# A change to a kernel

A Trainium2 kernel in raw Bass. Each change is traced through the code before it is run; then its result is given, and at the end why.

## The inputs

From the reference program:

~~~python
kernel_name = 'mk_seq_postln_d2_jaxref_r8_99eb1a'
~~~

The reference program's inputs, by name, type and shape:

~~~text
L0_attn_x: float32 [2, 1024, 128]
L0_attn_Wq: float32 [512, 128]
L0_attn_Wk: float32 [512, 128]
L0_attn_Wv: float32 [1024, 128]
L0_attn_Wg: float32 [1024, 128]
L0_attn_Wo: float32 [128, 1024]
L0_attn_gn_weight: float32 [1024]
L0_attn_gn_bias: float32 [1024]
L0_ffn_norm1_w: float32 [128]
L0_ffn_norm2_w: float32 [128]
L0_ffn_Wq: float32 [128, 128]
L0_ffn_Wdkv: float32 [64, 128]
L0_ffn_Wuk: float32 [128, 64]
L0_ffn_Wuv: float32 [128, 64]
L0_ffn_Wo: float32 [128, 128]
L0_ffn_ln_g: float32 [64]
L0_ffn_ln_b: float32 [64]
L0_ffn_gate_w: float32 [4, 128]
L0_ffn_gate_b: float32 [4]
L0_ffn_W1: float32 [4, 512, 128]
L0_ffn_b1: float32 [4, 512]
L0_ffn_W2: float32 [4, 128, 512]
L0_ffn_b2: float32 [4, 128]
L1_attn_Wq: float32 [128, 128]
L1_attn_bq: float32 [128]
L1_attn_Wk: float32 [128, 128]
L1_attn_bk: float32 [128]
L1_attn_Wv: float32 [128, 128]
L1_attn_bv: float32 [128]
L1_attn_Wo: float32 [128, 128]
L1_ffn_weight: float32 [128, 128]
~~~

## The kernel

This version passes the check below. Parts that the changes do not touch are left out, as marked.

~~~python
from contextlib import ExitStack
from itertools import accumulate
import concourse.bass as bass
from concourse import mybir
import numpy as np
F32 = mybir.dt.float32
BF16 = mybir.dt.bfloat16
I32 = mybir.dt.int32
U32 = mybir.dt.uint32
ALU = mybir.AluOpType
ACT = mybir.ActivationFunctionType
AX = mybir.AxisListType
P = 128
B, T = 2, 1024
NT = T // P
NTILE = B * NT
RH, RD, RV = 8, 64, 128
AH, AD = 16, 8
HG = 4
NG = AH // HG
NS = 3
VROWS, VW = 32, AD + 1
KV = 64
NE, HID = 4, 512
EM = HID // P
PARTS = 3
HALF = 64
Q_OF, K_OF = (0, 0, 0, 1, 1, 1, 2), (0, 1, 2, 0, 1, 2, 0)
NPROD = len(Q_OF)
SROWS = NPROD * AD
MROWS = SROWS + PARTS
EROWS = MROWS + 2
RSQRT_SEED = float(0x5F3759DF)
MASKED = -1e30
NEG = -1e9
QSCALE = AD ** -0.5
C = 512
QT = C // P
MAXIMA = HG * QT
O_LAG, N_LAG, Y_LAG = 2, 4, 6
SORTED = NT + NE - 1
W1S = 4
PROBS = 3
def as_bf16(a):
    u = np.ascontiguousarray(a, dtype=np.float32).view(np.uint32)
    half = ((u + 0x7FFF + ((u >> 16) & 1)) >> 16).astype(np.uint16)
    return np.ascontiguousarray(half).view(np.float32)
def constants():
# ... lines 49 to 77 left out
    c["c_kcos"] = np.tile(cos8, (AH, 1)).astype(f)
    c["c_ksin"] = np.tile(sin8, (AH, 1)).astype(f)
# ... lines 80 to 106 left out
def swap_halves(w):
    return w.reshape(AH, 2, AD // 2, -1)[:, ::-1].reshape(AH * AD, -1)
# ... lines 109 to 143 left out
class Arena:
    def __init__(self, tensor, words):
        self.tensor, self.words, self.at, self.most = tensor, words, 0, 0
    def tile(self, *shape, dtype=F32, rows=P):
# ... lines 148 to 153 left out
        if dtype != F32:
            a = a.bitcast(dtype)
        if len(shape) == 1:
            return a
        names = " ".join("abcde"[:len(shape)])
        sizes = {k: s for k, s in zip("abcde", shape)}
        return a.rearrange(f"p ({names}) -> p {names}", **sizes)
def build(nc, d, out, phases=5):
    ctx = ExitStack()
    with ctx:
        words = 52000
        A = Arena(ctx.enter_context(nc.sbuf_tensor("arena", [P, words], F32)), words)
        PS = ctx.enter_context(nc.psum_tensor("banks", [P, 8, 512], F32))
        def sem(name):
            return ctx.enter_context(nc.semaphore(name))
        def bank(b):
            return PS[:, b, :]
        def pair(q):
            return PS[:, 2 * q:2 * q + 2, :].rearrange("p b n -> p (b n)")
        q_dram = nc.dram_tensor("q_products", [2, B, P, NPROD, T], BF16, kind="Internal").ap()
        k_dram = nc.dram_tensor("k_products", [2, B, P, NPROD, T], BF16, kind="Internal").ap()
        xs_dram = [nc.dram_tensor(f"sorted_rows_{b}", [SORTED * P, P + 1], F32, kind="Internal").ap() for b in range(B)]
        ys_dram = [nc.dram_tensor(f"expert_rows_{b}", [T + SORTED * P, P], F32, kind="Internal").ap() for b in range(B)]
        X = A.tile(NTILE, P)
        ident = A.tile(P)
        masks = A.tile(12, P, dtype=BF16)
        identb = masks[:, 9, :]
        stats = A.tile(NTILE, 6)
        mv = A.tile(NTILE, 2)
        newt = A.tile(2, 16)
        rstd = A.tile(16)
        epst = A.tile(2)
        sq = A.tile(P)
        xss, xrr, shift = A.tile(NTILE), A.tile(NTILE), A.tile(NTILE)
        U = A.tile(NTILE, P)
        common_end = A.at
        wqk, wv, wg = A.tile(2 * RH * RD), A.tile(RH * RV), A.tile(RH * RV)
        wo = A.tile(RH, P)
        gn = A.tile(2, RH)
        decay, gchunk = A.tile(RH * P), A.tile(4 * P)
        rcos, rsin = A.tile(NT, RD // 2), A.tile(NT, RD // 2)
        gq, gk = A.tile(RH), A.tile(RH)
        stacks_at = A.at
        XT = A.tile(NTILE, P)
        rc, rs = A.tile(2 * RH * RD), A.tile(2 * RH * RD)
        rot = [A.tile(2 * RH * RD) for _ in range(2)]
        outputs_at = A.at
        qd = [A.tile(RH * RD) for _ in range(2)]
        kd = [A.tile(RH * RD) for _ in range(2)]
        qkT = A.tile(8, P)
        vv = [A.tile(RH, P) for _ in range(2)]
        sm = A.tile(RH, P)
        state = [A.tile(4 * P) for _ in range(2)]
        stdec = A.tile(4 * P)
        oc = [A.tile(RH, P) for _ in range(2)]
        wmean, gvar, grs, gnt = A.tile(RH), A.tile(RH), A.tile(RH), A.tile(2, RH)
        osq = A.tile(RH, P)
        on = A.tile(RH, P)
        sig = A.tile(RH, P)
        ga = A.tile(RH, P)
        uu = A.tile(RH, P)
        retention_end = A.at
        V = A.tile(B, NT, AH, VW)
        mx = [A.tile(2, MAXIMA) for _ in range(2)]
        nm1, nm2 = A.tile(P, rows=MAXIMA), A.tile(P, rows=MAXIMA)
        nmp = [A.tile(PARTS, P, dtype=BF16, rows=MAXIMA) for _ in range(2)]
        pick_at = A.at
        kq = [[A.tile(C) for _ in range(2)] for _ in range(2)]
        hn_at = A.at
        rem = [[A.tile(C) for _ in range(2)] for _ in range(2)]
        parts = [[A.tile(PARTS, C, dtype=BF16) for _ in range(2)] for _ in range(2)]
        lst, lmv = A.tile(QT, 6), [A.tile(QT, 2) for _ in range(2)]
        lvar, lrs, ltmp = ([A.tile(QT) for _ in range(2)] for _ in range(3))
        latent_at = A.at
        wq2, wuk2 = A.tile(2, P), A.tile(2, P, rows=KV)
        wdkv, wuv = A.tile(KV), A.tile(P, rows=KV)
        norms, lnp = A.tile(2), A.tile(2, rows=KV)
        latent_end = A.at
        wout, token, bqs = A.tile(P), A.tile(NT), A.tile(1)
        table_at = A.at
        tab_cos, tab_sin = A.tile(T), A.tile(T)
        group_at = A.at
        hn_, hT = [A.tile(QT, P) for _ in range(2)], [A.tile(C) for _ in range(2)]
        lat, latT = [A.tile(QT, KV) for _ in range(2)], [A.tile(C, rows=KV) for _ in range(2)]
        raw = [[A.tile(C) for _ in range(2)] for _ in range(2)]
        group_end = A.at
        A.at = common_end
        Pr = [A.tile(HG, C) for _ in range(PROBS)]
        assert A.at <= stacks_at
        A.at = stacks_at
        slots = [(A.tile(2, 2, C, dtype=BF16), A.tile(2, T, dtype=BF16)) for _ in range(NS)]
        Qs, Ks = zip(*slots[1:], slots[0])
        assert A.at <= outputs_at
        A.at = outputs_at
        tw, twp, twn = A.tile(P), A.tile(P), A.tile(P)
        tsum, tsc, thalf = A.tile(1), A.tile(1), A.tile(1)
        ones = A.tile(P)
        t_xT = A.tile(NTILE, P)
        osb = A.tile(2, 512)
        rden = A.tile(NT // 2, HG)
        On = A.tile(NT, P)
        OT = A.tile(T)
        h2T, yg = A.tile(T), A.tile(NT, P)
        b2, w2 = A.tile(NE * P), A.tile(NE * EM, P)
        assert A.at <= retention_end
        A.at = table_at
        w1 = [A.tile(HID) for _ in range(W1S)]
        assert A.at <= group_at
        A.at = group_at
        xs, hsT, hid = A.tile(SORTED, P + 1), A.tile(SORTED * P), [A.tile(HID) for _ in range(2)]
        hn = A.tile(NT, P + 1)
        assert A.at <= group_end
        A.at = latent_at
        wqkv, bqk, bv = A.tile(3, P), A.tile(2), A.tile(P)
        gate, enorm = A.tile(NE), A.tile(2)
        assert A.at <= latent_end
        A.at = pick_at
        b1, gateb, steps = A.tile(NE * EM), A.tile(NE), A.tile(NT + SORTED + 1)
        logit, hot, top, left = A.tile(NT, NE), A.tile(NT, NE), A.tile(NT), A.tile(NT)
        hotb = A.tile(NT + 1, NE, dtype=BF16)
        rank, over, need, start = A.tile(NT, NE), A.tile(NE, NT), A.tile(NE), A.tile(NE)
        slot_f, slot_i = A.tile(NT), A.tile(NT, dtype=U32)
        past, whose = A.tile(SORTED + 1, NE - 1), A.tile(SORTED + 1)
        A.at += -A.at % 4
        whose_i = A.tile(2, SORTED + 1, dtype=I32)
        b1_of, pick1 = A.tile(SORTED + 1, EM), A.tile(SORTED + 1, EM)
        assert A.at <= hn_at
        hT1 = [OT[:, c * C:(c + 1) * C] for c in range(2)]
        load = {k: sem("load_" + k) for k in ("x_first", "wqk", "x", "qk", "rest", "gv", "wo", "mask")}
        dve_step, pool_step, act_step = sem("dve_step"), sem("pool_step"), sem("act_step")
        xT_done, xT_copied = sem("xT_done"), sem("xT_copied")
        qk_done, rot_muls, rot_ready = sem("qk_done"), sem("rot_muls"), sem("rot_ready")
        k_rotated, k_first, idle_ready = sem("k_rotated"), sem("k_first"), sem("idle_ready")
        v_done, v_copied = sem("v_done"), sem("v_copied")
# ... lines 288 to 292 left out
        o_rstd, o_normed = sem("o_rstd"), sem("o_normed")
        g_done, g_silu = sem("g_done"), sem("g_silu")
        onT_done, onT_affine, u_ready = sem("onT_done"), sem("onT_affine"), sem("u_ready")
        y_done, y_added = sem("y_done"), sem("y_added")
        ln_rstd, ln_done = sem("ln_rstd"), sem("ln_done")
        stored = sem("stored")
# ... lines 299 to 303 left out
        lat_statted, lat_rooted, lat_ready = sem("lat_statted"), sem("lat_rooted"), sem("lat_ready")
        use_full, use_emptied = sem("bank7_full"), sem("bank7_emptied")
        part_stored = [[sem(f"{w}_parts_stored_{c}") for c in range(2)] for w in "qk"]
        PART_DMAS = (3, 3)
# ... lines 308 to 310 left out
        def chain(eng, s):
            def link(ins):
                counts[s.name] = counts.get(s.name, 0) + 1
                ins.then_inc(s, 1)
                eng.wait_ge(s, counts[s.name])
            return link
        def rsqrt(eng, link, y, v, tmp):
            link(eng.tensor_scalar(y.bitcast(I32), v.bitcast(I32), -0.5, RSQRT_SEED, ALU.mult, ALU.add))
            for k in range(3):
                link(eng.scalar_tensor_tensor(out=tmp, in0=y, scalar=-0.5, in1=y, op0=ALU.mult, op1=ALU.mult))
                link(eng.tensor_tensor(tmp, tmp, v, ALU.mult))
                ins = eng.scalar_tensor_tensor(out=y, in0=tmp, scalar=1.5, in1=y, op0=ALU.add, op1=ALU.mult)
                if k < 2:
                    link(ins)
            return ins
        def root_of(eng, link, y, v, tmp):
            link(eng.tensor_tensor(y, v, epst[:, 1:2].to_broadcast(list(v.shape)), ALU.pow))
            link(eng.tensor_tensor(tmp, y, y, ALU.mult))
            link(eng.tensor_tensor(tmp, tmp, v, ALU.mult))
            link(eng.tensor_scalar(tmp, tmp, -0.5, 1.5, ALU.mult, ALU.add))
            return eng.tensor_tensor(y, y, tmp, ALU.mult)
        def heads(a, n=RH):
            return a.rearrange("p (h v) -> p h v", h=n)
        def spread(a, n, w):
            return a.unsqueeze(2).to_broadcast([P, n, w])
        def statistics(v_, link, lo, hi):
            for i in range(lo, hi):
                ins = v_.bn_stats(stats[:, i, :], X[:, i, :])
            link(ins)
            for i in range(lo, hi):
                ins = v_.bn_aggr(mv[:, i, :], stats[:, i, :])
            link(ins)
        def parted(eng, kind, m):
            if m >= 0:
                eng.wait_ge(pj[kind], m + 1)
        def ready(e, s, n):
            if n >= 1:
                e.wait_ge(s, n)
        def stored_wait(eng, w, i):
            if i >= 2:
                eng.wait_ge(part_stored[w][i % 2], 16 * PART_DMAS[w] * (i // 2))
        def first_of(m):
            return NT - 1 + QT * m
        USES = {(first_of(m) + i // 2, i % 2): (kind, m) for m in range(2)
                for i, kind in enumerate("T A Q S L K KS V".split())}
        USE = {at: i for i, at in enumerate(sorted(USES))}
        def norm1_rooted(link, m):
            g_ = nc.gpsimd
            t = slice(QT * m, QT * (m + 1))
            link(g_.tensor_tensor(xss[:, t], newt[:, 1, t], newt[:, 1, t], ALU.mult))
            link(g_.tensor_tensor(xss[:, t], xss[:, t], mv[:, t, 1], ALU.mult))
            link(g_.tensor_scalar(xss[:, t], xss[:, t], 1e-6, None, ALU.add))
            return root_of(g_, link, xrr[:, t], xss[:, t], newt[:, 0, t])
        def norm1_scaled(m):
            for i in range(QT * m, QT * (m + 1)):
                ins = nc.vector.tensor_scalar(X[:, i, :], X[:, i, :], mv[:, i, 0:1], newt[:, 1, i:i + 1],
                                              ALU.subtract, ALU.mult)
            return ins
        def norm1_made(m):
            for i in range(QT * m, QT * (m + 1)):
                ins = nc.scalar.activation(hn_[m % 2][:, i % QT, :], X[:, i, :], ACT.Copy, scale=xrr[:, i:i + 1])
            return ins
        def latents_rooted(link, m):
            g_, c = nc.gpsimd, m % 2
            link(g_.tensor_scalar(lvar[c], lmv[c][:, :, 1], 1e-5, None, ALU.add))
            return root_of(g_, link, lrs[c], lvar[c], ltmp[c])
        def rotated(link, w, m):
            g_ = nc.gpsimd
            cols = slice(m % 2 * C, (m % 2 + 1) * C)
            link(g_.tensor_tensor(raw[w][0], raw[w][0], tab_cos[:, cols], ALU.mult))
            link(g_.tensor_tensor(raw[w][1], raw[w][1], tab_sin[:, cols], ALU.mult))
            return g_.tensor_tensor(kq[w][m % 2], raw[w][0], raw[w][1], ALU.add)
        def latents_statted(link, m):
            v_, c = nc.vector, m % 2
            for t in range(QT):
                ins = v_.bn_stats(lst[:, t, :], lat[c][:, t, :])
            link(ins)
            for t in range(QT):
                ins = v_.bn_aggr(lmv[c][:, t, :], lst[:, t, :])
            return ins
        def latents_scaled(m):
            c = m % 2
            for t in range(QT):
                ins = nc.vector.tensor_scalar(lat[c][:, t, :], lat[c][:, t, :], lmv[c][:, t, 0:1], lrs[c][:, t:t + 1],
                                              ALU.subtract, ALU.mult)
            return ins
        def gate_product(pe, i):
            for s in range(RH):
                ins = nc.tensor.matmul(bank(s // 4)[:, (s % 4) * P:(s % 4 + 1) * P],
                                       wg[:, s * P:(s + 1) * P], XT[:, i, :], start=True, stop=True)
            ins.then_inc(g_done, 1)
        def project_out(pe, i):
            pe.wait_ge(u_ready, i + 1)
            ready(pe, y_added, i)
            ready(pe, use_emptied, sum(at <= (i + 2, 1) for at in USES))
            for s in range(RH):
                ins = nc.tensor.matmul(bank(7)[:, 0:P], uu[:, s, :], wo[:, s, :],
                                       start=(s == 0), stop=(s == RH - 1))
            ins.then_inc(y_done, 1)
        def turn_normed(pe, i):
            pe.wait_ge(o_normed, i + 1)
            pe.wait_ge(sc_masked, min(i + 2, NTILE))
            for s in range(RH):
                ins = nc.tensor.transpose(bank(4 + s // 4)[:, (s % 4) * P:(s % 4 + 1) * P], on[:, s, :], ident)
            ins.then_inc(onT_done, 1)
        def keep_output(act, i):
            act.wait_ge(o_done, i + 1)
            ready(act, o_normed, i - 1)
            nc.scalar.activation(oc[i % 2].rearrange("p s t -> p (s t)"), pair(1), ACT.Copy).then_inc(o_kept, 1)
            act.wait_ge(o_kept, i + 1)
            ready(act, var_summed, i)
            nc.scalar.activation(osq, oc[i % 2], ACT.Square).then_inc(o_squared, 1)
        def affine(act, i):
            act.wait_ge(onT_done, i + 1)
            ready(act, u_ready, i)
            for s in range(RH):
                ins = nc.scalar.activation(ga[:, s, :], bank(4 + s // 4)[:, (s % 4) * P:(s % 4 + 1) * P],
                                           ACT.Identity, scale=gn[:, 0, s:s + 1], bias=gn[:, 1, s:s + 1])
            ins.then_inc(onT_affine, 1)
        def open_gate(act, i):
            act.wait_ge(g_done, i + 1)
            ready(act, u_ready, i)
            nc.scalar.activation(sig.rearrange("p s t -> p (s t)"), pair(0), ACT.Silu).then_inc(g_silu, 1)
        def sum_squares(dve, i):
            dve.wait_ge(o_squared, i + 1)
            ready(dve, o_rstd, i)
            nc.vector.tensor_reduce(gvar, osq, AX.X, ALU.add).then_inc(var_summed, 1)
        def gated(dve, i):
            dve.wait_ge(onT_affine, i + 1)
            dve.wait_ge(g_silu, i + 1)
            ready(dve, y_done, i)
            nc.vector.tensor_tensor(uu, ga, sig, ALU.mult).then_inc(u_ready, 1)
        def normalise(dve, i):
            dve.wait_ge(o_rstd, i + 1)
            ready(dve, onT_done, i)
            nc.vector.tensor_tensor(on, oc[i % 2], spread(grs, RH, P), ALU.mult).then_inc(o_normed, 1)
        def add_output(dve, link, i):
            v_ = nc.vector
            dve.wait_ge(y_done, i + 1)
            v_.tensor_tensor(X[:, i, :], bank(7)[:, 0:P], X[:, i, :], ALU.add).then_inc(y_added, 1)
            dve.wait_ge(y_added, i + 1)
            link(v_.bn_stats(stats[:, i, :], X[:, i, :]))
            link(v_.bn_aggr(mv[:, i, :], stats[:, i, :]))
        def group_root(pool, link, i):
            g_ = nc.gpsimd
            pool.wait_ge(var_summed, i + 1)
            link(g_.tensor_scalar(gvar, gvar, 1.0 / RV, 1e-5, ALU.mult, ALU.add))
            ready(pool, o_normed, i)
            root_of(g_, link, grs, gvar, gnt[:, 0, :]).then_inc(o_rstd, 1)
        def part0(w, m):
            return nc.scalar.activation(parts[w][m % 2][:, 0, :], kq[w][m % 2], ACT.Copy)
        def remainder(e_, w, m):
            return e_.tensor_tensor(rem[w][m % 2], kq[w][m % 2], parts[w][m % 2][:, 0, :], ALU.subtract)
        def part1(w, m):
            return nc.scalar.activation(parts[w][m % 2][:, 1, :], rem[w][m % 2], ACT.Copy)
        def part2(e_, w, m):
            return e_.tensor_tensor(parts[w][m % 2][:, 2, :], rem[w][m % 2], parts[w][m % 2][:, 1, :], ALU.subtract)
        block = ctx.enter_context(nc.Block())
        @block.sync
        def _(sp):
            sp.dma_start(ident, d["c_ident"]).then_inc(load["x_first"], 16)
            x_in = d["x"].rearrange("(n p) d -> p n d", p=P)
            sp.dma_start(X[:, 0:4, :], x_in[:, 0:4, :]).then_inc(load["x_first"], 16)
            sp.dma_start(wqk, d["r_wqk"]).then_inc(load["wqk"], 16)
            sp.dma_start(rcos, d["c_rcos"]).then_inc(load["qk"], 16)
            sp.dma_start(rsin, d["c_rsin"]).then_inc(load["qk"], 16)
            sp.dma_start(gq, d["c_gq"]).then_inc(load["qk"], 16)
            sp.dma_start(gk, d["c_gk"]).then_inc(load["qk"], 16)
            sp.dma_start(X[:, 4:, :], x_in[:, 4:, :]).then_inc(load["x"], 16)
            sp.dma_start(wv, d["r_wv"]).then_inc(load["gv"], 16)
            sp.dma_start(wg, d["r_wg"]).then_inc(load["gv"], 16)
            sp.dma_start(decay, d["c_decay"].rearrange("p s t -> p (s t)")).then_inc(load["rest"], 16)
            sp.dma_start(gchunk, d["c_gchunk"].rearrange("p s t -> p (s t)")).then_inc(load["rest"], 16)
            sp.dma_start(wo, d["r_wo"]).then_inc(load["wo"], 16)
            sp.dma_start(gn, d["r_gn"]).then_inc(load["wo"], 16)
            sp.dma_start(masks.rearrange("p m q -> p (m q)").bitcast(F32), d["c_mask"].rearrange("p m q -> p (m q)")) \
              .then_inc(load["mask"], 16)
            for t, name in ((tab_cos, "c_kcos"), (tab_sin, "c_ksin"), (wq2, "k_wq"), (wdkv, "k_wdkv"),
                            (wuk2, "k_wuk"), (wuv, "k_wuv"), (wout, "k_wo"), (norms, "k_norm"), (lnp, "k_ln"),
# ... lines 490 to 494 left out
        def _(pe):
            def turn_x(q):
                for k in range(4):
                    i = 4 * q + k
                    ins = nc.tensor.transpose(bank(2 + q)[:, k * P:(k + 1) * P], X[:, i, :], ident)
                ins.then_inc(xT_done, 1)
            def use_bank7(n, slot):
                if (n, slot) not in USES:
                    return
                kind, m = USES[n, slot]
                i, c, bk = USE[n, slot], m % 2, bank(7)
                if i == 0:
                    pe.wait_ge(load2, 160)
                pe.wait_ge(qkT_copied, n + 1)
                ready(pe, use_emptied, i)
                if kind == "T":
                    pe.wait_ge(n1_made, m + 1)
                    for t in range(QT):
                        ins = nc.tensor.transpose(bk[:, t * P:(t + 1) * P], hn_[c][:, t, :], ident)
                elif kind == "A":
                    for t in range(QT):
                        ins = nc.tensor.matmul(bk[:, t * KV:(t + 1) * KV], hT[c][:, t * P:(t + 1) * P], wdkv,
                                               start=True, stop=True)
                elif kind in ("Q", "S"):
                    ins = nc.tensor.matmul(bk, wq2[:, "QS".index(kind), :], hT[c], start=True, stop=True)
                elif kind == "L":
                    pe.wait_ge(lat_ready, m + 1)
                    for t in range(QT):
                        ins = nc.tensor.transpose(bk[0:KV, t * P:(t + 1) * P], lat[c][:, t, :], ident)
                elif kind in ("K", "KS"):
                    ins = nc.tensor.matmul(bk, wuk2[:, ("K", "KS").index(kind), :], latT[c], start=True, stop=True)
                else:
                    for t in range(QT):
                        ins = nc.tensor.matmul(bk[:, t * P:(t + 1) * P], latT[c][:, t * P:(t + 1) * P], wuv,
                                               start=True, stop=True)
                ins.then_inc(use_full, 1)
            def project_qk(n):
                for c in range(2):
                    ins = nc.tensor.matmul(bank(c), XT[:, n, :], wqk[:, c * 512:(c + 1) * 512], start=True, stop=True)
                ins.then_inc(qk_done, 1)
            def idle(n):
                for _ in range(n):
                    nc.tensor.matmul(bank(7)[:, 0:P], uu[:, 0, :], uu[:, 1, :], start=True, stop=True)
            pe.wait_ge(idle_ready, 1)
            idle(6)
            pe.wait_ge(load["x_first"], 32)
            turn_x(0)
            idle(2)
            pe.wait_ge(load["wqk"], 16)
            pe.wait_ge(xT_copied, 1)
            for n in range(-1, NTILE):
                this = 0 <= n < NTILE
                first, last = n % NT == 0, n % NT == NT - 1
                if n == 0:
                    idle(6)
                    pe.wait_ge(rot_muls, 1)
                    project_qk(1)
                    pe.wait_ge(k_rotated, 1)
                if this:
                    pe.wait_ge(rot_ready, n + 1)
                    ready(pe, y_added, n - 2)
                    ready(pe, state_ready, n)
                    for p4 in range(4):
                        nc.tensor.transpose(bank(6)[:, p4 * P:(p4 + 1) * P], qd[n % 2][:, p4 * P:(p4 + 1) * P], ident)
                    for p4 in range(4):
                        ins = nc.tensor.transpose(bank(7)[:, p4 * P:(p4 + 1) * P],
                                                  rot[n % 2][:, 512 + p4 * P:512 + (p4 + 1) * P], ident)
                    ins.then_inc(qkT_done, 1)
                if n + 1 < NTILE and n != 0:
                    ready(pe, g_silu, n - 1)
                    project_qk(n + 1)
                if n == -1:
                    pe.wait_ge(load["x"], 16)
                    for q in range(1, 4):
                        turn_x(q)
                    pe.wait_ge(xT_copied, 4)
                if this:
                    if n == 0:
                        pe.wait_ge(wv_centred, 1)
                    ready(pe, o_kept, n)
# ... lines 575 to 577 left out
                    ins.then_inc(v_done, 1)
                    use_bank7(n, 0)
                    pe.wait_ge(qkT_copied, n + 1)
                    ready(pe, onT_affine, n - 1)
# ... lines 582 to 587 left out
                    pe.wait_ge(v_copied, n + 1)
                    ready(pe, state_ready, n)
                    if not first:
                        for p4 in range(4):
                            for par in range(2):
                                rows = slice(par * RD, (par + 1) * RD)
                                nc.tensor.matmul(bank(2 + par)[:, p4 * P:(p4 + 1) * P], qkT[rows, p4, :],
                                                 state[(n - 1) % 2][rows, p4 * P:(p4 + 1) * P],
                                                 start=(p4 == 0), stop=False, skip_group_check=True)
                i = n - 1
                if 0 <= i < NTILE:
                    if n == 1:
                        pe.wait_ge(load["gv"], 32)
                    if n + 1 < NTILE:
                        pe.wait_ge(rot_muls, n + 2)
                    else:
                        pe.wait_ge(g_silu, i)
                    gate_product(pe, i)
                use_bank7(n, 1)
                if this:
                    if last:
                        nc.tensor.matmul(bank(6)[:, 0:P], ident, ident, start=True, stop=True).then_inc(delta_done, 1)
                    else:
                        if n == 0:
                            pe.wait_ge(k_first, 1)
                        for p4 in range(4):
                            for par in range(2):
                                ins = nc.tensor.matmul(
                                    PS[par * RD:(par + 1) * RD, 6, p4 * P:(p4 + 1) * P],
                                    kd[n % 2][:, (2 * p4 + par) * RD:(2 * p4 + par + 1) * RD],
                                    vv[n % 2][:, 4 * par + p4, :], start=True, stop=True)
                        ins.then_inc(delta_done, 1)
                if this:
                    pe.wait_ge(sc_masked, n + 1)
                    for s in range(RH):
                        ins = nc.tensor.matmul(bank(2 + s // 4)[:, (s % 4) * P:(s % 4 + 1) * P], sm[:, s, :],
                                               vv[n % 2][:, s, :], start=first, stop=True, skip_group_check=not first)
                    ins.then_inc(o_done, 1)
                if n >= 1:
                    turn_normed(pe, n - 1)
                if n >= 2:
                    project_out(pe, n - 2)
        @block.vector
        def _(dve):
            v_ = nc.vector
            link = chain(dve, dve_step)
            dve.wait_ge(load["qk"], 64)
            for n in range(-1, NTILE):
                this = 0 <= n < NTILE
                if n >= 1:
                    sum_squares(dve, n - 1)
                if n + 1 < NTILE:
# ... lines 640 to 648 left out
                    v_.scalar_tensor_tensor(out=rs4[:, :, 0, :], in0=qk4[:, :, 1, :], scalar=-1.0, in1=sinb,
                                            op0=ALU.mult, op1=ALU.mult)
                    v_.tensor_tensor(rs4[:, :, 1, :], qk4[:, :, 0, :], sinb, ALU.mult).then_inc(rot_muls, 1)
                    dve.wait_ge(rot_muls, n + 2)
                    ready(dve, qkT_done, n)
                    v_.tensor_tensor(rot[(n + 1) % 2][:, 512:1024], rc[:, 512:1024], rs[:, 512:1024],
                                     ALU.add).then_inc(k_rotated, 1)
                if n == -1:
                    dve.wait_ge(k_rotated, 1)
                    v_.tensor_tensor(heads(kd[0]), heads(rot[0][:, 512:1024]), spread(gk, RH, RD), ALU.mult) \
                      .then_inc(k_first, 1)
                    dve.wait_ge(load["gv"], 32)
                    link(v_.tensor_reduce(wmean, heads(wv), AX.X, ALU.add))
                    link(v_.tensor_scalar(wmean, wmean, 1.0 / RV, None, ALU.mult))
# ... lines 663 to 665 left out
                if this:
                    if n == 0:
                        dve.wait_ge(load["rest"], 32)
                    dve.wait_ge(sc_done, n + 1)
                    ready(dve, o_done, n)
# ... lines 671 to 688 left out
                for m in range(3):
# ... lines 690 to 697 left out
                    if n == at:
                        pos = USE[at, 1]
                        dve.wait_ge(use_emptied, pos + 1)
                        latents_statted(link, m).then_inc(lat_statted, 1)
                        dve.wait_ge(lat_statted, m + 1)
# ... lines 703 to 713 left out
        def _(pool):
            g_ = nc.gpsimd
            link = chain(pool, pool_step)
            g_.memset(uu[:, 0:2, :], 0.0).then_inc(idle_ready, 1)
            link(g_.memset(epst[:, 1:2], -0.5))
            link(g_.memset(V[:, :, :, :, AD:VW].rearrange("p b t h e -> p (b t h) e"), 1.0))
            pool.wait_ge(load["qk"], 64)
            for n in range(-1, NTILE):
                if 0 <= n < NTILE:
                    if n == 0:
                        pool.wait_ge(load["rest"], 32)
                    ready(pool, state_ready, n)
                    if n % NT:
# ... lines 727 to 738 left out
                if n + 1 < NTILE:
                    m = n + 1
                    pool.wait_ge(rot_muls, m + 1)
                    ready(pool, qkT_done, m - 1)
                    link(g_.tensor_tensor(rot[m % 2][:, 0:512], rc[:, 0:512], rs[:, 0:512], ALU.add))
# ... lines 744 to 749 left out
                for m in range(2):
                    at = first_of(m)
                    if n == at + 2:
                        if m == 0:
                            pool.wait_ge(load2, 160)
                        pool.wait_ge(use_emptied, USE[at + 1, 1] + 1)
                        rotated(link, 0, m).then_inc(pj["q_full"], 1)
                    if n == at + 3:
                        pool.wait_ge(use_emptied, USE[at + 3, 0] + 1)
                        rotated(link, 1, m).then_inc(pj["k_full"], 1)
        @block.scalar
        def _(act):
# ... lines 762 to 767 left out
            def empty_bank7(n, slot):
                if (n, slot) not in USES:
                    return
                kind, m = USES[n, slot]
                i, c, bk = USE[n, slot], m % 2, bank(7)
                if i == 0:
# ... lines 774 to 786 left out
                    ins = s_.activation(raw[1][("K", "KS").index(kind)], bk, ACT.Copy)
                else:
                    ins = s_.activation(V[:, 0, QT * c:QT * (c + 1), :, 0:AD].rearrange("p t h e -> p (t h) e"),
                                        bk.rearrange("p (x e) -> p x e", e=AD), ACT.Copy)
                ins.then_inc(use_emptied, 1)
            act.wait_ge(load["wo"], 32)
            for n in range(NTILE):
                if n >= 1:
                    keep_output(act, n - 1)
                if n < NTILE:
                    act.wait_ge(qkT_done, n + 1)
                    ready(act, o_done, n)
                    s_.activation(qkT.rearrange("p s t -> p (s t)"), pair(3), ACT.Copy).then_inc(qkT_copied, 1)
                if n >= 2:
                    affine(act, n - 2)
                if n < NTILE:
                    act.wait_ge(v_done, n + 1)
                    ready(act, o_done, n - 1)
                    s_.activation(vv[n % 2].rearrange("p s t -> p (s t)"), pair(1), ACT.Copy).then_inc(v_copied, 1)
                empty_bank7(n, 0)
                for m in range(2):
                    at = first_of(m)
                    if n == at + 3:
                        parted(act, "q_full", m)
# ... lines 811 to 844 left out
        GROUPS = [range(4 * g, min(4 * g + 4, SORTED)) for g in range((SORTED + 3) // 4)]
        e_sorted = [sem(f"e_sorted_{b}") for b in range(B)]
        xs_loaded = [[sem(f"sorted_loaded_{b}_{g}") for g in range(len(GROUPS))] for b in range(B)]
        ys_put = [sem(f"expert_rows_put_{b}") for b in range(B)]
        ys_back = [sem(f"expert_rows_back_{h}") for h in range(2)]
        x_summed, x_statted, x_rooted, x1_ready = (sem("x_" + k) for k in ("summed", "statted", "rooted", "scaled"))
        BLOCKS = 2 * B * NG
        MS = 2 * BLOCKS
        BANKS = 4
        S_BANK, SCORES, AV_BANK = 4, 3, 7
        STACK_DMAS, LATE_DMAS = 4, 2
        LOAD_AT = {7: (0, 3), 10: (1, 4), 11: (9, 12)}
        LEADS, AHEAD = (12, 12), 8
        def tiles(m):
            return QT if m < BLOCKS and m % 2 == 0 else NT
        def first_unit(m):
            return sum(tiles(k) for k in range(m))
        us = [(m, j) for m in range(MS) for j in range(tiles(m))]
        NU = len(us)
        CROSS = first_unit(BLOCKS)
        def maxima_of(m, j):
            c = m % 2
            if m < BLOCKS:
                return (QT * (c + 1) - 1 - j % QT, c if j // QT == c else 0)
            return QT * c + j // 2, j % 2
        def queries(m, kt):
            c = m % 2
            return (c * C if m >= BLOCKS else max(kt * P, c * C)), (c + 1) * C
        def narrow(m, kt):
            lo, hi = queries(m, kt)
            return hi - lo <= C // 2
        def narrow_scan(m, j):
            qt, kc = maxima_of(m, j)
            return m < BLOCKS and kc == m % 2 and qt % QT < QT // 2
        score_use, exps_of = {}, []
        for s, (m, kt) in enumerate(us):
            for x in range(HG // 2):
                if x == 0 or not narrow(m, kt):
                    score_use[s, x] = len(exps_of)
                    each = 2 if narrow(m, kt) else 1
                    exps_of += [HG * s + 2 * x + each, HG * s + 2 * x + 2 * each]
        def scanned(u):
            if u < AHEAD:
                return u - AHEAD
            if u < 2 * LEADS[0] - AHEAD:
                return (u - AHEAD) // 2
            if u < CROSS:
                return u - LEADS[0]
            if u < CROSS + NT:
                return CROSS - 7 + (u - CROSS) // 2
            return max(u - LEADS[1], CROSS - 7 + NT // 2)
        def experts_of(b):
# ... lines 897 to 900 left out
            at = [(-7, ("square", (b, 0))), (-6, ("square", (b, 1))), (0, ("square", (b, 2))), (1, ("square", (b, 3))),
                  (1, ("norm", b)), (4, ("H", (b, 0))), (4, ("H", (b, 1))), (5, ("G", b)),
                  (7, ("C", b)), (7, ("sort", b)), (8, ("steer", b)), (9, ("bias", b)), (9, ("base", b))]
            at += [(tile - 1 + max(0, 4 * g // pace - (pace == 4)), ("x", (b, g))) for g in range(len(GROUPS))]
            for i in range(SORTED + 1):
                step = tile + min(i, SORTED - 1) // pace
                at += [(step, ("h", (b, i)))] * (i < SORTED) + [(step, ("y", (b, i - 1)))] * (i > 0)
                at += [(step + 1, ("put", (b, i - 1)))] * (i > 0)
            at += [(end, ("sum", b)), (end + 1, ("stat", (b, 0))), (end + 2 - near, ("stat", (b, 1))),
                   (end + 2 - near, ("root", b))]
            for c, k in enumerate((one, two)):
# ... lines 912 to 929 left out
        def order():
# ... lines 931 to 952 left out
            for step, e in ((-13, ("ones", 0)), (-12, ("L", 0)), (-11, ("L", 1)), (-11, ("Ls", 0)), (-10, ("W", 0)), (-9, ("Ls", 1)), (-9, ("T", 0)),
                            (-8, ("T", 1)), (-8, ("P", 0)), (-8, ("R", 0)), (-7, ("P", 1)), (-6, ("R", 1)), (-5, ("Rs", 0)),
                            (-4, ("L", 2)), (-4, ("Rs", 1)), (-2, ("Ls", 2)), (-1, ("Ta", 2)), (-1, ("P", 2)), (-1, ("R", 2))):
                after.setdefault(NU + step, []).append(e)
            assert max(map(len, scans.values())) <= HG // 2
            seq = []
            for s in range(min(after), NU + 1):
                pairs = [("A", (u, x)) for u in scans.get(s, []) for x in range(1 if narrow_scan(*us[u]) else 2)]
                for x in range(2):
                    if (s, x) in score_use:
                        seq.append(("S", (s, x)))
                    seq += pairs[(x * len(pairs) + 1) // 2:((x + 1) * len(pairs) + 1) // 2]
                    if -6 <= s < 0:
                        seq.append(("warm", 2))
# ... lines 967 to 974 left out
        RINGED = "A M O N Y W T Ta P H G C x h y D k q v T0 Q QS lat KL K KS V0".split()
        BY_ACT, BY_BOTH = "M H x k q Ta T0 Q QS lat KL K KS V0".split(), "h"
# ... lines 977 to 979 left out
        home, before = [], []
        held = [None] * BANKS
        for r in range(len(ring)):
            age = [-1 if u is None else u for u in held]
            if wide[r]:
# ... lines 985 to 998 left out
        def emptied(eng, items):
            of_dve = [by_dve[r] for r in items if ring[r][0] not in BY_ACT]
            of_act = [by_act[r] for r in items if ring[r][0] in BY_ACT or ring[r][0] in BY_BOTH]
            if of_dve:
                eng.wait_ge(ring_dve, max(of_dve))
            if of_act:
                eng.wait_ge(ring_act, max(of_act))
        def taken(eng, kind, k):
            emptied(eng, [place[kind, k]])
        def scored(m):
            return HG * first_unit(m + 1)
        def rows_of(b, i):
            return slice(i * P, (i + 1) * P)
        def attention():
            def ring_bank(r):
                return home[r]
# ... lines 1015 to 1053 left out
                def load_picks_of(b):
                    sp.dma_start(gateb, d["e_gateb"].to_broadcast([P, NE])).then_inc(load_picks, 16)
                    sp.dma_start(steps, d["c_steps"].to_broadcast([P, NT + SORTED + 1])).then_inc(load_picks, 16)
                    sp.dma_start(b1, d["e_b1"]).then_inc(load_picks, 16)
                def load_sorted(b):
                    sp.wait_ge(e_sorted[b], 16 * NT)
                    if b:
                        sp.wait_ge(ys_put[b - 1], 16 * SORTED)
                    rows = xs_dram[b].rearrange("(i p) o -> p i o", p=P)
                    for g, tiles_ in enumerate(GROUPS):
                        t = slice(tiles_[0], tiles_[-1] + 1)
                        sp.dma_start(xs[:, t, :], rows[:, t, :]).then_inc(xs_loaded[b][g], 16)
                def load_steer(b):
                    sp.wait_ge(e_steered, b + 1)
                    _, values = nc.values_load_multi_w_load_instructions(
                        whose_i[0:1, 0, :], (mybir.EngineType.SP,), min_val=0, max_val=(NE - 1) * HID,
                        skip_runtime_bounds_check_because="a count of at most 3 of 3 comparisons, times 512")
                    return values
                def load_w1(b, i, steer):
                    z = b * SORTED + i
                    if z >= W1S:
                        sp.wait_ge(ring_full, place["h", divmod(z - W1S, SORTED)] + 1)
                    sp.dma_start(w1[z % W1S], d["e_w1"][:, bass.ds(steer[i], HID)]).then_inc(load_w1s[z % W1S], 16)
                def fetch_rows(b):
                    sp.wait_ge(ys_put[b], 16 * SORTED)
                    sp.wait_ge(x_summed, 2 * b)
                    rows = ys_dram[b][0:T].rearrange("(t p) o -> p t o", p=P)
                    for c in range(2):
                        t = slice(QT * c, QT * (c + 1))
                        sp.dma_start(yg[:, t, :], rows[:, t, :]).then_inc(ys_back[c], 16)
                def load_all(n):
                    load_stack(n, 0)
                    load_stack(n, 1)
                def route(b, paced):
                    steer = load_steer(b)
                    load_sorted(b)
                    for i in range(W1S):
                        sp.wait_ge(score_done, HG * (paced + i // 2))
                        load_w1(b, i, steer)
                    for i in range(W1S, SORTED):
                        load_w1(b, i, steer)
# ... lines 1095 to 1138 left out
            def _(pool):
                g_ = nc.gpsimd
                link = chain(pool, pool_step)
                for kind, k in order():
# ... lines 1143 to 1195 left out
                    elif kind == "put":
                        b, i = k
                        taken(pool, "y", k)
                        g_.indirect_dma_start(ys_dram[b], bass.IndirectOffsetOnAxis(xs[:, i, P:].bitcast(U32), 0),
                                              xs[:, i, 0:P], None).then_inc(ys_put[b], 16)
                    elif kind == "sum":
                        for c in range(2):
                            t = slice(k * NT + QT * c, k * NT + QT * (c + 1))
# ... lines 1204 to 1243 left out
            def _(pe):
                pe.wait_ge(load["mask"], 16)
                def warm(bk, n):
                    for _ in range(n):
                        nc.tensor.matmul(bk, identb, masks[:, 4:8, :].rearrange("p m q -> p (m q)"), start=True, stop=True)
                steer = [None] * B
                why = "a count of at most 3 of 3 comparisons, times 512"
                for kind, k in order():
                    if kind in RINGED:
                        r = place[kind, k]
                        bk = bank(ring_bank(r))
                        emptied(pe, before[r])
                        for q in (q for q, u in opened.items() if u == r):
                            pe.wait_ge(o_kept if q >= 2 else g_silu, NTILE)
                    if kind == "D16a":
                        pe.wait_ge(g_silu, k)
                        gate_product(pe, k)
                    elif kind == "D16b":
                        project_out(pe, k - 1)
                    elif kind == "warm":
                        warm(bank(6), k)
                    elif kind == "D16c":
                        turn_normed(pe, k)
                    elif kind == "D17a":
                        project_out(pe, k)
                    elif kind == "A":
# ... lines 1270 to 1508 left out
            def _(act):
                link = chain(act, act_step)
                s_ = nc.scalar
                for kind, k in order():
                    if kind == "D16a":
                        keep_output(act, k)
                    elif kind == "D16b":
                        affine(act, k - 1)
                        open_gate(act, k)
                    elif kind == "D17a":
                        affine(act, k)
                    elif kind == "S":
                        s, x = k
# ... lines 1522 to 1605 left out
                    elif kind == "x":
                        b, g = k
                        r = place[kind, k]
                        act.wait_ge(ring_full, r + 1)
                        w = len(GROUPS[g]) * P
                        s_.activation(hsT[:, g * C:g * C + w], bank(ring_bank(r))[:, 0:w], ACT.Copy,
                                      scale=enorm[:, 1:2]).then_inc(ring_act, 1)
# ... lines 1613 to 1660 left out
                def shifted(lo, hi):
                    return v_.scalar_tensor_tensor(out=shift[:, lo:hi], in0=mv[:, lo:hi, 0], scalar=-1.0,
                                                   in1=newt[:, 1, lo:hi], op0=ALU.mult, op1=ALU.mult)
                def scaled(kind, k):
                    lo, hi = k * QT, (k + 1) * QT
                    if k >= B:
                        shifted(lo + QT // 2, hi).then_inc(x2_shift if kind[0] == "L" else t_shift, 1)
                    for i in range(lo, lo + QT // 2 if k >= B or kind[0] == "R" else hi):
                        ins = v_.tensor_scalar(X[:, i, :], X[:, i, :], mv[:, i, 0:1], newt[:, 1, i:i + 1],
                                               ALU.subtract, ALU.mult)
                    ins.then_inc(x2_ready if kind[0] == "L" else t_normed, 1)
# ... lines 1672 to 1863 left out
        def load_ones(sp, k):
            for r in range(2):
                k_rows = Ks[k][HALF * r + SROWS:HALF * r + EROWS].rearrange("p x t -> p (x t)").bitcast(F32)
                q_rows = Qs[k][HALF * r + MROWS:HALF * r + EROWS].rearrange("p c x t -> p (c x t)").bitcast(F32)
                sp.dma_start(k_rows, d["c_krows"]).then_inc(ones_loaded[k], 16)
                sp.dma_start(q_rows, d["c_qrows"]).then_inc(ones_loaded[k], 16)
        def finish():
            @block.sync
            def _(sp):
                rows = out.rearrange("(n p) d -> p n d", p=P)
                for q in range(NTILE // QT):
                    t = slice(q * QT, (q + 1) * QT)
                    sp.wait_ge(t_normed, q + 1)
                    if q < B:
                        sp.wait_ge(t_odd, q + 1)
                    else:
                        sp.wait_ge(t_late, q - B + 1)
                    sp.dma_start(rows[:, t, :], X[:, t, :]).then_inc(stored, 16)
                sp.wait_ge(stored, 16 * NTILE // QT)
# ... lines 1883 to 1885 left out
_OUT = (B, T, P)
def kernel(**inputs):
    import concourse.bacc as _bacc
    from concourse.bass_utils import run_bass_kernel_spmd as _run
    nc = _bacc.Bacc("TRN2", target_bir_lowering=False, num_devices=1)
    arrays = layout(inputs)
    d = {k: nc.dram_tensor(k, v.shape, mybir.dt.from_np(v.dtype), kind="ExternalInput").ap()
         for k, v in arrays.items()}
    out = nc.dram_tensor("out", (B * T, P), F32, kind="ExternalOutput").ap()
    build(nc, d, out)
    r = _run(nc, [arrays], core_ids=[0])
    return r.results[0]["out"].reshape(_OUT)
~~~

## The check

Each version is built for the chip and then run in the instruction-level simulator with its race detector on. The run must end, and the outputs must be finite and agree with the reference within bounds. A version can fail by a data race, a semaphore race, a deadlock, NaN or inf, wrong values, a read of memory that it has not written, or a refusal by the build. The simulator fills memory that was never written with NaN and refuses most reads of bytes that still belong to an earlier tile. The race detector takes semaphore waits and drains, with what follows from them, as order. Queue order serves between TensorE's matmuls and transposes, except in the row-tile case below; on another engine it does not order a compute instruction's write after an earlier compute instruction's read, whatever the distance. It also counts as data races, when nothing orders them, two engines on one PSUM bank and 32-partition quadrant, reads included; two matmuls from different row tiles of one tiling mode into one bank and quadrant; and two Pool instructions in which different Q7 cores both read or both write the same 16 partitions, the cores being counted from each operand's start partition. A wait on an engine's compute instruction covers its earlier compute instructions. Most reads of SBUF or PSUM bytes last written under another tensor's name are refused, padding included.

## Change 1, to the kernel above

~~~diff
--- before.py
+++ after.py
@@ -399,12 +399,17 @@
                 ins = nc.tensor.matmul(bank(s // 4)[:, (s % 4) * P:(s % 4 + 1) * P],
                                        wg[:, s * P:(s + 1) * P], XT[:, i, :], start=True, stop=True)
             ins.then_inc(g_done, 1)
+        def y_bank(i):
+            return 0 if i < NTILE - 2 else 7
         def project_out(pe, i):
             pe.wait_ge(u_ready, i + 1)
             ready(pe, y_added, i)
-            ready(pe, use_emptied, sum(at <= (i + 2, 1) for at in USES))
+            if i < NTILE - 2:
+                pe.wait_ge(g_silu, i + 2)
+            else:
+                ready(pe, use_emptied, len(USES))
             for s in range(RH):
-                ins = nc.tensor.matmul(bank(7)[:, 0:P], uu[:, s, :], wo[:, s, :],
+                ins = nc.tensor.matmul(bank(y_bank(i))[:, 0:P], uu[:, s, :], wo[:, s, :],
                                        start=(s == 0), stop=(s == RH - 1))
             ins.then_inc(y_done, 1)
         def turn_normed(pe, i):
@@ -447,7 +452,7 @@
         def add_output(dve, link, i):
             v_ = nc.vector
             dve.wait_ge(y_done, i + 1)
-            v_.tensor_tensor(X[:, i, :], bank(7)[:, 0:P], X[:, i, :], ALU.add).then_inc(y_added, 1)
+            v_.tensor_tensor(X[:, i, :], bank(y_bank(i))[:, 0:P], X[:, i, :], ALU.add).then_inc(y_added, 1)
             dve.wait_ge(y_added, i + 1)
             link(v_.bn_stats(stats[:, i, :], X[:, i, :]))
             link(v_.bn_aggr(mv[:, i, :], stats[:, i, :]))
@@ -552,7 +557,7 @@
                     pe.wait_ge(k_rotated, 1)
                 if this:
                     pe.wait_ge(rot_ready, n + 1)
-                    ready(pe, y_added, n - 2)
+                    ready(pe, use_emptied, sum(at <= (n - 1, 1) for at in USES))
                     ready(pe, state_ready, n)
                     for p4 in range(4):
                         nc.tensor.transpose(bank(6)[:, p4 * P:(p4 + 1) * P], qd[n % 2][:, p4 * P:(p4 + 1) * P], ident)
@@ -562,6 +567,7 @@
                     ins.then_inc(qkT_done, 1)
                 if n + 1 < NTILE and n != 0:
                     ready(pe, g_silu, n - 1)
+                    ready(pe, y_added, n - 2)
                     project_qk(n + 1)
                 if n == -1:
                     pe.wait_ge(load["x"], 16)
@@ -793,12 +799,12 @@
             for n in range(NTILE):
                 if n >= 1:
                     keep_output(act, n - 1)
+                if n >= 2:
+                    affine(act, n - 2)
                 if n < NTILE:
                     act.wait_ge(qkT_done, n + 1)
                     ready(act, o_done, n)
                     s_.activation(qkT.rearrange("p s t -> p (s t)"), pair(3), ACT.Copy).then_inc(qkT_copied, 1)
-                if n >= 2:
-                    affine(act, n - 2)
                 if n < NTILE:
                     act.wait_ge(v_done, n + 1)
                     ready(act, o_done, n - 1)
@@ -1257,6 +1263,7 @@
                             pe.wait_ge(o_kept if q >= 2 else g_silu, NTILE)
                     if kind == "D16a":
                         pe.wait_ge(g_silu, k)
+                        pe.wait_ge(y_added, k - 1)
                         gate_product(pe, k)
                     elif kind == "D16b":
                         project_out(pe, k - 1)
~~~

### Trace

1. The hunks, in diff order.
 - `y_bank(i)`: new; bank 0 for i < 14 (NTILE = B*NT = 16), bank 7 for i = 14 and 15.
 - `project_out`: the output moves to `bank(y_bank(i))[:, 0:P]`. For i < 14 the wait on `use_emptied` becomes `g_silu >= i + 2`; otherwise it is `use_emptied >= len(USES)`.
 - `add_output`: the VectorE read follows the same bank.
 - Head of the TensorE loop: `ready(pe, y_added, n - 2)` becomes a `use_emptied` wait, ahead of the transposes into banks 6 and 7.
 - `if n + 1 < NTILE and n != 0`: gains `ready(pe, y_added, n - 2)` before `project_qk(n + 1)`, which writes banks 0 and 1.
 - ScalarE loop: `affine(act, n - 2)` moves ahead of the copy into `qkT`.
 - "D16a": gains `pe.wait_ge(y_added, k - 1)` before `gate_product(pe, k)`.

2. Operands. The product is `[P, 128]` fp32 in one bank, and VectorE takes one PSUM input and one SBUF input. Each is legal as it was for bank 7. `start=(s == 0)` clears written-bits over bank 0, but in the loop the other users of bank 0 are `project_qk` and `gate_product`, both with `start=True, stop=True`, and no accumulation of theirs is open when y starts.

3. Does the new `g_silu` wait protect the gate product still in bank 0? At TensorE trip n, `gate_product(pe, n - 1)` writes banks 0 and 1, and `project_out(pe, n - 2)` then waits for `g_silu >= n`. The n-th increment comes from `open_gate(act, n - 1)`, which reads `pair(0)`. At n = 2, y(0) waits for 2, so gates 0 and 1 have been read; at n = 9, y(7) waits for 9; at n = 15, y(13) waits for 15. The ScalarE read is finished before y overwrites it.

4. Could that wait hang? The main-loop call of `open_gate` is in a left-out part, but its trip can be bounded. `project_qk(n + 1)` waits `g_silu >= n - 1` before V of trip n is issued, and ScalarE at trip n stops on `v_done >= n + 1` before the left-out lines. So `open_gate(n - 2)` must be issued by ScalarE trip n - 1, hence `open_gate(n - 1)` by trip n. It needs `g_done >= n`, which TensorE gives earlier in trip n, and `u_ready >= n - 1`, which is `gated(n - 2)`, the very increment y(n - 2) already waited for. `gated(n - 2)` needs `y_done >= n - 2`, from the trip before. The cycle does not exist in the printed waits.

5. Is bank 7 still protected at the head? USES holds 16 entries: m = 0 fills (7,0) to (10,1), m = 1 fills (11,0) to (14,1). At n = 8 the head waits for 2 emptied, at n = 12 for 10, at n = 15 for 16. Within a trip, `use_bank7` waits `qkT_copied >= n + 1` and `use_emptied >= i`. y no longer sits in bank 7 during the loop, so no VectorE read of it remains to be waited for there. y(14) goes to bank 7 after trip 15's `qkT_copied >= 16` and with 16 uses emptied; y(15) waits `y_added >= 15`. Bank 7 is covered.

6. The moved `affine`. At ScalarE trip n it waits `onT_done >= n - 1`, from `turn_normed(n - 2)` in TensorE trip n - 1, and `u_ready >= n - 2`, from `gated(n - 3)`. Both belong to the previous trip and need nothing of trip n's `qkT` copy. Its data path (banks 4 and 5 into `ga`) keeps its own waits, so only timing changes.

7. Now the reuse of bank 0 after y. Which write comes next after y(j), issued at the end of trip j + 2? For trips up to n = 14 it is `project_qk(n + 1)`. There `ready(pe, y_added, n - 2)` demands y(0) to y(n - 3): at n = 3, 1 (y(0)); at n = 8, 6 (y(5)); at n = 14, 12 (y(11)). In each case the y of the preceding trip has been read. Moving that wait adds no hang either, since the old head wait already stood before `project_qk` in the same trip.

8. The last trip, n = 15: `n + 1 < NTILE` is 16 < 16, false. So neither `project_qk` nor the moved `y_added` wait is issued. The next writer of bank 0 is `gate_product(pe, 14)`, through `else: pe.wait_ge(g_silu, i)`, i.e. `g_silu >= 14`. Bank 0 then holds y(12), written at the end of trip 14 and read by VectorE in `add_output(dve, link, 12)`, which makes `y_added` 13. The old head wait at n = 15 was exactly `y_added >= 13`; it is gone.

9. Does some other wait at n = 15, ahead of gate 14, imply that read?
 - `g_silu >= 14` is `open_gate(13)`, which needs `u_ready >= 13`, i.e. `gated(12)`. That precedes y(12).
 - `rot_ready >= 16` rests on the rotation for tile 15, made in VectorE trip 14. The muls of that trip need `project_qk(15)`, issued before y(12).
 - `use_emptied >= 16` covers V at (14,1), filled before y(12).
 - `o_kept >= 15` and `qkT_copied >= 16` lead to `keep_output(14)` (`o_done >= 15`, `o_normed >= 13`, `var_summed >= 14`) and to the moved `affine(13)` (`onT_done >= 14`, `u_ready >= 13`). None requires y(12).
 - `v_copied >= 16` adds `v_done` and `o_done`; `onT_affine >= 14` is `affine(13)` again.
 - `state_ready >= 15` rests on `delta_done >= 15`, which TensorE gives in trip 14 before y(12). Its VectorE instruction's place relative to `add_output` is in left-out lines; only if it came after that add would it cover the read.
 - `pe.wait_ge(y_added, i)` inside `project_out(13)` demands 13, but comes after gate 14 has been written.

10. Could bank sharing be harmless here? `gate_product(14)` writes bank 0 columns 0 to 127 with s = 0, the very columns VectorE reads for y(12). The Trainium skill's PSUM page says that a TensorE write against a VectorE read in one bank and quadrant raises a collision and is not arbitrated, so the pair needs a semaphore.

11. "D16a": with k = 15 it waits `y_added >= 14`, so y(13) has been read before gate 15. The tail was covered there; the trip just before it was not. Ring banks 0 and 1 afterwards wait on `g_silu` of NTILE, after gate 15, so bank 0 closes.

12. Weighing: waits for step 4's cycle close, bank 7 closes, and trips up to 14 close. What remains is `gate_product(14)` over y(12) in bank 0 with no visible order after VectorE's read: a data race on PSUM, independent of timing to a detector that takes waits and drains, with what follows from them, as order. The one reservation is the left-out place of `state_ready` on VectorE. The forecast is a data race.

Verdict before the run: it fails with a data race (chance of passing: 14 in 100).

### Result

The version failed with a data race.

~~~text
PsumBankConflict: PSUM bank conflict (core 0): PE WRITE(banks) and the earlier DVE READ(banks) both use PSUM bank 0, partitions 0-31, and nothing orders them: the earlier instruction is DVE instruction #249 and engine PE is only synchronized with DVE instructions through #248.
Prior Instruction I-2025 : DVE TensorTensor wait:S[y_done]>=13 out=[dt.float32@arena_set+1536:[[52000, 128], [1, 128]]] in=[dt.float32@banks_set:[[4096, 128], [1, 128]], dt.float32@arena_set+1536:[[52000, 128], [1, 128]]] op=AluOpType.add  update:S[y_added]++1
Current Instruction I-1427 :  PE Matmult wait:S[g_silu]>=14 out=[dt.float32@banks_set:[[4096, 128], [1, 128]]] in=[dt.float32@arena_set+13314:[[52000, 128], [1, 128]], dt.float32@arena_set+7394:[[52000, 128], [1, 128]]] start_tensor_calc=True stop_tensor_calc=True tile_size=(128, 128) tile_position=(0, 0) 
~~~

## Trying a fix

Steps 8, 9 and 12 found this. The `PE` write waiting `S[g_silu]>=14` is gate 14's first product; DVE #249, waiting `S[y_done]>=13`, reads y(12) in bank 0, and `PE` knows DVE only through #248. The `else` branch must supply `y_added >= 13`.

~~~diff
--- before.py
+++ after.py
@@ -609,4 +609,5 @@
                     else:
                         pe.wait_ge(g_silu, i)
+                        pe.wait_ge(y_added, i - 1)
                     gate_product(pe, i)
                 use_bank7(n, 1)
~~~

At n = 15 the branch has i = 14, so the new wait asks for 13, the increment carried by VectorE's read of y(12). The original head wait asked for the same count earlier in this trip, so no new cycle should arise. Earlier trips are covered before `project_qk`. The remaining risk is the tail: "D16a" asks for 14, and the place of VectorE's add for y(13) is in left-out lines. A pass is likely. Chance of passing: 88 in 100.

The patched version passed the check.

The run confirms that the added wait closes the reported pair and that no fault or deadlock shows behind it, the tail at "D16a" included; the patched version was not run on a chip. It cures the fault: TensorE now stays behind the read of y(12). The added wait acts in trip 15 alone; the rest of the change stays. No hunk was tested alone.

## Why change 1 failed

The check's rule decides: two engines on one PSUM bank and quadrant need an order between them, reads included. By the Trainium skill's PSUM page the hardware neither arbitrates nor stalls, and colliding reads mostly return wrong data, so a chip is exposed whenever the two accesses overlap (not run). Before the change y stood in bank 7, which the gate product does not write, and the head wait ran in trip 15 as well.

The trace in hindsight. The forecast of the trace was right, by the true cause: step 8 found the missing wait and step 9 tested the substitutes. The message also settles the doubt on `state_ready` in step 9: no wait of TensorE covered the read. Step 4 leaned on the left-out call of `open_gate`; its bound comes from printed waits, and the patched version ran to its end without a deadlock.

To carry over. When a semaphore wait is moved into a conditional branch, trace every trip in which the condition fails, here n = 0 and the last one, and look for an order between the last read of the bank and its next writer, from a wait or from what a wait implies.
